# Graph convolution's exact-adjacency path: TensorE transposes of the bf16 adjacency in place of DMA transposes, with the branch condition revised

A Trainium2 kernel in raw Bass, reviewed for correctness before it was run.

## The reference

~~~python
import numpy as np
import jax
import jax.numpy as jnp
def _softmax(x, axis=-1):
    return jax.nn.softmax(x, axis=axis)
def _gelu(x):
    return jax.nn.gelu(x, approximate=True)
def _silu(x):
    return jax.nn.silu(x)
def _sigmoid(x):
    return jax.nn.sigmoid(x)
def _layernorm(x, axis=-1, eps=1e-05):
    m = jnp.mean(x, axis=axis, keepdims=True)
    v = jnp.var(x, axis=axis, keepdims=True)
    return (x - m) / jnp.sqrt(v + eps)
def _scatter_add(tgt, idx, src, axis=0):
    return tgt.at[idx].add(src)
def _segment_sum(src, seg, n):
    return jax.ops.segment_sum(src, seg, n)
kernel_name = 'mk_adj_preln_d2_adj_r2_608ef7'
def setup_inputs(seed: int=0):
    np.random.seed(seed)
    _w = jnp.asarray
    def _rec_inputs():
        import jax
        import jax.numpy as jnp
        _gk = jax.random.key(seed)
        x = -0.0002928 + 1 * jax.random.normal(jax.random.fold_in(_gk, 1), (4096, 256), jnp.float32)
        _a = jax.random.bernoulli(jax.random.fold_in(_gk, 2), 0.000976562, (4096, 4096))
        _a = jnp.logical_or(_a, jnp.swapaxes(_a, -1, -2))
        _a = jnp.logical_or(_a, jnp.eye(4096, dtype=bool))
        _af = _a.astype(jnp.float32)
        adj = _af
        return (x, adj)
    x, adj = _rec_inputs()
    def _L0_gnn_setup():
        import jax, jax.numpy as jnp
        import numpy as np
        N = 4096
        D = 256
        L = 2
        NEG_SLOPE = 0.01
        def _gat_layer(x, W, adj):
            proj = x @ W
            Wh, Ws = jnp.split(proj, 2, axis=-1)
            scores = Wh @ Ws.T
            a = jax.nn.softmax(scores, axis=-1) * adj
            out = a @ Wh
            out = out + x
            return jax.nn.leaky_relu(out, NEG_SLOPE)
        key = jax.random.key(seed)
        k1, k2, k3 = jax.random.split(key, 3)
        inputs = jax.random.normal(k1, (N, D), dtype=jnp.float32)
        adj = jax.random.randint(k2, (N, N), 0, 2).astype(jnp.float32)
        W_stack = jax.random.normal(k3, (L, D, 2 * D), dtype=jnp.float32) * (1.0 / np.sqrt(D))
        return {'inputs': inputs, 'adj': adj, 'W_stack': W_stack}
    _L0_gnn_all = _L0_gnn_setup()
    _L0_gnn_in = {k: v for k, v in _L0_gnn_all.items() if k in ('W_stack',)}
    del _L0_gnn_all
    def _L1_gnn_setup():
        import jax, jax.numpy as jnp
        import numpy as np
        N = 4096
        IN_C = 256
        OUT_C = 256
        key = jax.random.key(seed)
        k1, k2, k3 = jax.random.split(key, 3)
        adj_matrix = jax.random.uniform(k1, (N, N), dtype=jnp.float32)
        x = jax.random.uniform(k2, (N, IN_C), dtype=jnp.float32)
        weight = jax.random.uniform(k3, (IN_C, OUT_C), dtype=jnp.float32) / 4 - 0.125
        return {'x': x, 'adj_matrix': adj_matrix, 'weight': weight}
    _L1_gnn_all = _L1_gnn_setup()
    _L1_gnn_in = {k: v for k, v in _L1_gnn_all.items() if k in ('weight',)}
    del _L1_gnn_all
    return {'x': x, 'adj': adj, 'L0_gnn_W_stack': _L0_gnn_in['W_stack'], 'L1_gnn_weight': _L1_gnn_in['weight']}
def reference(x, adj, L0_gnn_W_stack, L1_gnn_weight):
    import jax
    import jax.numpy as jnp
    def _L0_gnn_ref(inputs, adj, W_stack):
        import jax, jax.numpy as jnp
        import numpy as np
        N = 4096
        D = 256
        L = 2
        NEG_SLOPE = 0.01
        def _gat_layer(x, W, adj):
            proj = x @ W
            Wh, Ws = jnp.split(proj, 2, axis=-1)
            scores = Wh @ Ws.T
            a = jax.nn.softmax(scores, axis=-1) * adj
            out = a @ Wh
            out = out + x
            return jax.nn.leaky_relu(out, NEG_SLOPE)
        x = inputs
        for l in range(W_stack.shape[0]):
            x = _gat_layer(x, W_stack[l], adj)
        return x
    def _L1_gnn_ref(x, adj_matrix, weight):
        import jax, jax.numpy as jnp
        import numpy as np
        N = 4096
        IN_C = 256
        OUT_C = 256
        n = adj_matrix.shape[0]
        deg = jnp.sum(adj_matrix, axis=1)
        dinv = (deg + 1.0) ** (-0.5)
        aug = dinv[:, None] * (adj_matrix + jnp.eye(n, dtype=adj_matrix.dtype)) * dinv[None, :]
        return jax.nn.relu(aug @ x @ weight)
    h = jnp.maximum(_layernorm(x, axis=-1), 0.0)
    x = x + _L0_gnn_ref(h, adj, L0_gnn_W_stack)
    h = jnp.maximum(_layernorm(x, axis=-1), 0.0)
    x = x + _L1_gnn_ref(h, adj, L1_gnn_weight)
    return x
_drawn_inputs = setup_inputs
def setup_inputs(seed=0):
    import zlib
    import numpy as np
    out = dict(_drawn_inputs(seed))
    spreads = {}
    factors = {'L0_gnn_W_stack': 3.848}
    for name, (base, spread) in spreads.items():
        noise = np.random.default_rng([zlib.crc32(name.encode()), seed]).standard_normal(out[name].shape)
        drawn = base * np.exp(spread * noise) if base else spread * noise
        out[name] = jnp.asarray(drawn.astype(out[name].dtype))
    for name, factor in factors.items():
        out[name] = (out[name] * factor).astype(out[name].dtype)
    return out
~~~

## The kernel before

This version passed the check below.

Parts that the change does not touch are left out, as marked.

~~~python
from contextlib import ExitStack
import concourse.bass as bass
from concourse import mybir
def gnn_kernel(nc, x, adj, w_stack, w_conv, out):
    f32 = mybir.dt.float32
    f32r = mybir.dt.float32r
    bf16 = mybir.dt.bfloat16
    ALU = mybir.AluOpType
    ACT = mybir.ActivationFunctionType
    AX = mybir.AxisListType
    ds = bass.ds
    P = 128
    N, D = x.shape
    LAYERS = w_stack.shape[0]
    TILES = N // P
    DH = D // P
    CW = 512
    CHUNKS = N // CW
    TPC = CW // P
    AW = 1024
    PIECES = N // AW
    CPP = AW // CW
    GROUPS = 4
    TPG = TILES // GROUPS
    EPS = 1e-5
    SLOPE = 0.01
    LEAD = 2
    COUNT_OWN_AT = (1, 3)
    COUNT_AT = (5, 7)
    COMPARE_AT = (0, 1, 3, 5)
# ... lines 31 to 33 left out
    with ctx:
        def sem(name):
            return ctx.enter_context(nc.semaphore(name))
        h_dram = nc.dram_tensor("h_dram", ((LAYERS + 1) * N, D), f32).ap()
        x1_dram = nc.dram_tensor("x1_dram", (N, D), f32).ap()
        adj_bf_dram = nc.dram_tensor("adj_bf_dram", (PIECES, N, AW), bf16).ap()
        wht_dram = nc.dram_tensor("wht_dram", (TILES * P, 2 * DH * P), f32).ap()
        def sb(name, shape, dt, scope=ctx):
            return scope.enter_context(nc.sbuf_tensor(name, shape, dt))
        ln_scope = ExitStack()
        x_all = sb("x_all", [P, TILES, D], f32, ln_scope)
        ln_scope.close()
        wh_lo = sb("wh_lo", [P, TILES, D], f32r)
        wh_hi = sb("wh_hi", [P, TILES, D], f32r)
        pt = sb("pt", [P, 2, 2, CW], f32r)
        pt_hi, pt_lo = pt[:, :, 0, :], pt[:, :, 1, :]
        ident = sb("ident", [P, P], f32)
        inexact = sb("inexact", [P, TILES * PIECES], f32)
        inexact_row = sb("inexact_row", [P, 1], f32)
        inexact_most = sb("inexact_most", [P, 1], f32)
        inexact_flag = sb("inexact_flag", [P, 1], mybir.dt.int32)
        deg_part = sb("deg_part", [P, TILES, PIECES], f32)
        stats = sb("stats", [P, TILES, 6], f32)
        mean2 = sb("mean2", [P, TILES], f32)
        variance = sb("variance", [P, TILES], f32)
        radicand = sb("radicand", [P, 2, TILES], f32)
        root = sb("root", [P, 2, TILES], f32)
        inv_root = sb("inv_root", [P, 2, TILES], f32)
        ln_scale = sb("ln_scale", [P, TILES], f32)
        ln_bias = sb("ln_bias", [P, TILES], f32)
        layer_scope = ExitStack()
        ws_hi = sb("ws_hi", [P, DH, N], f32r, layer_scope)
        ws_lo = sb("ws_lo", [P, DH, N], f32r, layer_scope)
        adj_ring = sb("adj_ring", [P, PIECES, AW], f32, layer_scope)
        wht = sb("wht", [P, 2, 2, DH, P], f32r, layer_scope)
        proj_scope = ExitStack()
# ... lines 70 to 81 left out
        S = sb("S", [P, 2, N], f32, attn_scope)
# ... lines 83 to 85 left out
        x_in = sb("x_in", [P, 2, D], f32, attn_scope)
        x1_out = sb("x1_out", [P, 2, D], f32, attn_scope)
        adj_bf = sb("adj_bf", [P, 2, AW], bf16, attn_scope)
        chunk_max = sb("chunk_max", [P, 2, CHUNKS], f32, attn_scope)
        neg_max = sb("neg_max", [P, 2], f32, attn_scope)
        exp_sum = sb("exp_sum", [P, 2, CHUNKS], f32, attn_scope)
        row_sum = sb("row_sum", [P, 2], f32, attn_scope)
        inv_sum = sb("inv_sum", [P, 2], f32, attn_scope)
        attn_scope.close()
        layer_scope.close()
        conv_scope = ExitStack()
        x1 = sb("x1", [P, TILES, D], f32, conv_scope)
        adj_t = sb("adj_t", [P, 2, TILES, P], bf16, conv_scope)
        v_raw = sb("v_raw", [P, DH, D], f32, conv_scope)
        v_hi = sb("v_hi", [P, DH, D], f32r, conv_scope)
        v_lo = sb("v_lo", [P, DH, D], f32r, conv_scope)
        gch = sb("gch", [P, 2, TPC, D], f32, conv_scope)
        gt_hi = sb("gt_hi", [P, 2, DH, CW], f32r, conv_scope)
        gt_lo = sb("gt_lo", [P, 2, DH, CW], f32r, conv_scope)
        adj_tile = sb("adj_tile", [P, 2, N], f32, conv_scope)
        conv_y = sb("conv_y", [P, 3, D], f32, conv_scope)
        conv_out = sb("conv_out", [P, 2, D], f32, conv_scope)
        conv_scope.close()
        bank = [ctx.enter_context(nc.psum_tensor(f"bank{b}", [P, CW], f32)) for b in range(8)]
        SCORE_BANKS, TURN_BANKS, ACC_BANKS = bank[0:4], bank[4:6], bank[6:8]
        HT_BANKS, WH_BANKS, WS_BANKS, NAT_BANKS = bank[0:2], bank[2:4], bank[4:6], bank[6:8]
        G_BANKS = bank[2:4], bank[4:6]
        ident_zeroed, ident_ready = sem("ident_zeroed"), sem("ident_ready")
        x_landed = [sem(f"x_landed{g}") for g in range(GROUPS)]
        x1_landed = [sem(f"x1_landed{i}") for i in range(CHUNKS)]
        x1_ready, x1_stored = sem("x1_ready"), [sem(f"x1_stored{p}") for p in range(2)]
        stats_ready, tile_stats_ready = sem("stats_ready"), sem("tile_stats_ready")
        compared, bf_stored = sem("compared"), [sem(f"bf_stored{p}") for p in range(2)]
        inexact_row_ready, inexact_most_ready = sem("inexact_row_ready"), sem("inexact_most_ready")
        flag_ready = sem("flag_ready")
        adj_t_landed, adj_t_copied = [sem(f"adj_t_landed{p}") for p in range(2)], sem("adj_t_copied")
        radicand_ready, root_ready, ln_step = sem("radicand_ready"), sem("root_ready"), sem("ln_step")
        ln_coef_ready, h0_ready = sem("ln_coef_ready"), sem("h0_ready")
        w_landed, w_hi_ready, w_lo_ready = sem("w_landed"), sem("w_hi_ready"), sem("w_lo_ready")
        hch_landed = [sem(f"hch_landed{p}") for p in range(2)]
        ht_turned, ht_hi_ready, ht_lo_ready = sem("ht_turned"), sem("ht_hi_ready"), sem("ht_lo_ready")
        proj_made, proj_hi_ready, proj_lo_ready = sem("proj_made"), sem("proj_hi_ready"), sem("proj_lo_ready")
        nat_turned, nat_hi_copied, nat_lo_copied = sem("nat_turned"), sem("nat_hi_copied"), sem("nat_lo_copied")
        wt_stored = [sem(f"wt_stored{p}") for p in range(2)]
        wht_landed = [sem(f"wht_landed{p}") for p in range(2)]
        hres_landed = [sem(f"hres_landed{p}") for p in range(2)]
        adj_landed = [sem(f"adj_landed{q}") for q in range(PIECES)]
        scores_made, scores_copied, neg_max_ready = sem("scores_made"), sem("scores_copied"), sem("neg_max_ready")
        exp_done, masked, deg_counted = sem("exp_done"), sem("masked"), sem("deg_counted")
        turned, pt_hi_ready, pt_lo_ready = sem("turned"), sem("pt_hi_ready"), sem("pt_lo_ready")
        accumulated, acc_free = sem("accumulated"), sem("acc_free")
        row_sum_ready, inv_sum_ready, h_next_ready, tile_finished = sem("row_sum_ready"), sem("inv_sum_ready"), sem("h_next_ready"), sem("tile_finished")
        h_stored = [sem(f"h_stored{p}") for p in range(2)]
# ... lines 139 to 145 left out
        CONV = LAYERS * TILES
        H0_STORES = 16 * CHUNKS // 2
        PAIR = 2
        def first(i):
            return isinstance(i, int) and i == 0
        def rows(ap, start, tiles):
            return ap[ds(start, tiles * P), :].rearrange("(t p) d -> p t d", p=P)
        def three_passes(pe, acc, stationary, moving, start, stop):
            (s_hi, s_lo), (m_hi, m_lo) = stationary, moving
            pe.matmul(acc, s_hi, m_hi, start=start, stop=False)
            pe.matmul(acc, s_hi, m_lo, start=False, stop=False)
            return pe.matmul(acc, s_lo, m_hi, start=False, stop=stop)
        def by_adjacency(engine, exact, general):
            engine.wait_ge(flag_ready, 1)
            changed = engine.value_load(inexact_flag[0:1, 0:1], min_val=0, max_val=AW)
            with engine.If(changed == 1):
                exact()
            with engine.Else():
                general()
        block = ctx.enter_context(nc.Block())
        @block.sync
        def _(sp):
            for g in range(GROUPS):
                sp.dma_start(x_all[:, g * TPG:(g + 1) * TPG, :],
                             rows(x, g * TPG * P, TPG)).then_inc(x_landed[g], 16)
            with sp.Fori(0, LAYERS) as l:
                def load_chunk(i, par, i2=None):
                    if i2 is not None:
# ... lines 174 to 181 left out
                def load_adj(t, q):
                    sp.dma_start(adj_ring[:, q, :], adj[ds(t * P, P), q * AW:(q + 1) * AW]
                                 ).then_inc(adj_landed[q], 16)
                def load_wht(t, par):
# ... lines 186 to 191 left out
                def store_bf(t, q):
                    sp.wait_ge(deg_counted, (l * TILES + t) * CHUNKS + (q + 1) * CPP)
                    sp.dma_start(adj_bf_dram[q, ds(t * P, P), :], adj_bf[:, q % 2, :]
                                 ).then_inc(bf_stored[q % 2], 16)
                def store_wt(i, par):
# ... lines 197 to 214 left out
                with sp.Fori(0, CHUNKS // 2 - 1) as i2:
                    for par in range(2):
                        proj_step(i2 * 2 + par, par, i2, True)
                for par in range(2):
                    proj_step(CHUNKS - PAIR + par, par, None, False)
                for p in range(2):
                    sp.wait_ge(wt_stored[p], (l + 1) * (16 * 2 * DH * CHUNKS // 2))
# ... lines 222 to 227 left out
                def ahead(t, par, more):
                    g = l * TILES + t
                    if more:
                        sp.wait_ge(scores_made, g * CHUNKS + CHUNKS)
                        load_wht(t + 2, par)
                    for q in range(PIECES):
                        sp.wait_ge(compared, g * CHUNKS + (q + 1) * CPP)
                        load_adj(t + 1, q)
                        if q == 1:
# ... lines 237 to 241 left out
                    store_bf(t + 1, 1)
                with sp.Fori(0, TILES // 2 - 1) as t2:
                    for par in range(2):
                        ahead(t2 * 2 + par, par, True)
                ahead(TILES - PAIR, 0, False)
                for q in range(2, PIECES):
                    store_bf(TILES - 1, q)
            sp.wait_ge(scores_made, LAYERS * TILES * CHUNKS)
            for p in range(2):
                sp.wait_ge(x1_stored[p], LAYERS * (16 * TILES // 2) + 16 - 16 * TPC // 2)
            def load_x1(i):
                sp.dma_start(x1[:, i * TPC:(i + 1) * TPC, :], rows(x1_dram, i * CW, TPC)
                             ).then_inc(x1_landed[i], 16)
            load_x1(0)
            sp.dma_start(v_raw[:], w_conv.rearrange("(k p) n -> p k n", p=P)).then_inc(v_landed, 16)
            for i in range(1, CHUNKS - 1):
                load_x1(i)
            def load_turned(t, par, q):
                sp.dma_start_transpose(adj_t[:, par, q * AW // P:(q + 1) * AW // P, :],
                                       adj_bf_dram[q, ds(t * P, P), :]).then_inc(adj_t_landed[par], 16)
            for p in range(2):
                sp.wait_ge(bf_stored[p], LAYERS * (16 * TILES * PIECES // 2))
            for q in range(PIECES):
                load_turned(0, 0, q)
            for p in range(2):
                sp.wait_ge(x1_stored[p], LAYERS * (16 * TILES // 2) + 16)
            load_x1(CHUNKS - 1)
            for q in range(PIECES):
                load_turned(1, 1, q)
            for p in range(2):
                sp.wait_ge(h_stored[p], H0_STORES + LAYERS * (16 * TILES // 2))
            def conv_exact():
                with sp.Fori(0, TILES // 2 - 1) as t2:
                    for par in range(2):
                        for q in range(PIECES):
                            sp.wait_ge(adj_t_copied, (t2 * 2 + par) * PIECES + q + 1)
                            load_turned(t2 * 2 + par + PAIR, par, q)
            def conv_general():
                for par in range(2):
                    sp.dma_start(adj_tile[:, par, :], adj[par * P:(par + 1) * P, :]
                                 ).then_inc(adj_tile_landed[par], 16)
                with sp.Fori(0, TILES // 2 - 1) as t2:
                    for par in range(2):
                        sp.wait_ge(turned, (CONV + t2 * 2 + par) * CHUNKS + CHUNKS)
                        sp.dma_start(adj_tile[:, par, :], adj[ds((t2 * 2 + par + PAIR) * P, P), :]
                                     ).then_inc(adj_tile_landed[par], 16)
            by_adjacency(sp, conv_exact, conv_general)
            for p in range(2):
                sp.wait_ge(out_stored[p], 16 * TILES // 2)
        @block.gpsimd
        def _(pool):
            pool.memset(ident[:], 0.0).then_inc(ident_zeroed, 1)
            pool.wait_ge(ident_zeroed, 1)
            pool.affine_select(out=ident[:], in_=ident[:], compare_op=ALU.not_equal, fill=1.0, base=0,
                               pattern=[[-1, P]], channel_multiplier=1).then_inc(ident_ready, 1)
            with pool.Fori(0, LAYERS) as l:
                with pool.Fori(0, TILES // 2) as t2:
                    for par in range(2):
                        g = l * TILES + t2 * 2 + par
                        for c in range(CHUNKS):
                            q, part = c // CPP, c % CPP
                            if part == 0:
                                pool.wait_ge(adj_landed[q], (g + 1) * 16)
                            pool.wait_ge(exp_done, g * CHUNKS + c + 1)
                            s = S[:, par, c * CW:(c + 1) * CW]
                            pool.tensor_tensor(s, s, adj_ring[:, q, part * CW:(part + 1) * CW],
                                               ALU.mult).then_inc(masked, 1)
            pool.wait_ge(inexact_row_ready, 1)
            pool.partition_all_reduce(inexact_most[:], inexact_row[:], P, bass.bass_isa.ReduceOp.max
                                      ).then_inc(inexact_most_ready, 1)
        @block.scalar
        def _(act):
            for g in range(GROUPS):
# ... lines 315 to 318 left out
                for par in range(2):
                    chunk = g * 2 + par
                    with act.Fori(chunk * TPC, (chunk + 1) * TPC) as t:
                        act.activation(x_all[:, ds(t, 1), :], x_all[:, ds(t, 1), :], ACT.Relu,
                                       bias=ln_bias[:, ds(t, 1)], scale=ln_scale[:, ds(t, 1)]
# ... lines 324 to 329 left out
            def turned_hi(n, par):
                act.wait_ge(turned, n + 1)
                act.copy(pt_hi[:, par, :], TURN_BANKS[par][:, :]).then_inc(pt_hi_ready, 1)
            with act.Fori(0, LAYERS) as l:
                act.wait_ge(w_landed, (l + 1) * 16)
                act.copy(w_hi[:], w_raw[:]).then_inc(w_hi_ready, 1)
                def ht_hi_part(i, par):
                    for half in range(DH):
                        act.wait_ge(ht_turned, (l * CHUNKS + i) * DH + half + 1)
                        act.copy(ht_hi[:, par, half, :], HT_BANKS[half][:, :]).then_inc(ht_hi_ready, 1)
                def proj_hi_part(i, par, i2, m):
                    act.wait_ge(proj_made, (l * CHUNKS + i) * 4 + m + 1)
                    if m < DH:
                        if m == 0 and not first(i2):
                            act.wait_ge(wt_stored[par], (l * (CHUNKS // 2) + i2) * (16 * 2 * DH))
                        act.copy(wt_hi[:, par, m, :], WH_BANKS[m][:, :]).then_inc(proj_hi_ready, 1)
                    else:
                        act.copy(ws_hi[:, m - DH, ds(i * CW, CW)], WS_BANKS[m - DH][:, :]
# ... lines 348 to 374 left out
                def count_degree(t, q):
                    g = l * TILES + t
                    act.wait_ge(adj_landed[q], (g + 1) * 16)
                    if not (first(t) and q < 2):
                        act.wait_ge(compared, g * CHUNKS + (q - 1) * CPP)
                        act.wait_ge(bf_stored[q % 2], g * (16 * PIECES // 2) + (q // 2) * 16)
                    act.activation(adj_bf[:, q % 2, :], adj_ring[:, q, :], ACT.Copy,
                                   accum_out=deg_part[:, ds(t, 1), q:q + 1]
                                   ).then_inc(deg_counted, CPP)
                def store_h(t, par):
                    act.wait_ge(h_next_ready, l * TILES + t + 1)
# ... lines 386 to 388 left out
                    act.dma_start(x1_dram[ds(t * P, P), :], x1_out[:, par, :]).then_inc(x1_stored[par], 16)
                def step(t, par, more, before):
                    n = (l * TILES + t) * CHUNKS
                    for c in range(CHUNKS):
# ... lines 393 to 421 left out
                for p in range(2):
                    act.wait_ge(bf_stored[p], (l + 1) * (16 * TILES * PIECES // 2))
                act.wait_ge(x1_ready, (l + 1) * TILES)
                store_h(TILES - 1, 1)
# ... lines 426 to 432 left out
            act.wait_ge(v_landed, 16)
            act.copy(v_hi[:], v_raw[:]).then_inc(v_hi_ready, 1)
            act.wait_ge(ln_coef_ready, GROUPS + 1)
            act.wait_ge(x1_landed[0], 16)
            normalise(0, 0)
            def gt_hi_part(i, par):
                for half in range(DH):
                    act.wait_ge(gt_turned, i * DH + half + 1)
                    act.copy(gt_hi[:, par, half, :], HT_BANKS[half][:, :]).then_inc(gt_hi_ready, 1)
            def conv_proj_step(i, par, more):
                if more >= 1:
# ... lines 444 to 446 left out
                for b in range(2):
                    act.wait_ge(conv_proj_made, i * 2 + b + 1)
                    act.copy(wh_hi[:, ds(i * TPC + 2 * b, 2), :],
                             G_BANKS[par][b][:, :].rearrange("p (t d) -> p t d", d=D)).then_inc(conv_proj_hi, 1)
            gt_hi_part(0, 0)
            act.wait_ge(x1_landed[1], 16)
            normalise(1, 1)
            for i in range(PAIR):
                act.wait_ge(x1_landed[i + 2], 16)
                conv_proj_step(i, i, 2)
            for i in range(2 * PAIR, CHUNKS):
                act.wait_ge(x1_landed[i], 16)
            with act.Fori(1, CHUNKS // 2 - 1) as i2:
                for par in range(2):
                    conv_proj_step(i2 * 2 + par, par, 2)
            for par in range(2):
                conv_proj_step(CHUNKS - PAIR + par, par, 1 - par)
            def store_out(t, par):
                act.wait_ge(conv_out_ready, t + 1)
                act.dma_start(out[ds(t * P, P), :], conv_out[:, par, :]).then_inc(out_stored[par], 16)
            def copy_turned(t, par, t2, q):
                if q == 0:
                    act.wait_ge(adj_t_landed[par], (t2 + 1) * (16 * PIECES))
                act.wait_ge(accumulated, CONV * CHUNKS + (t * PIECES + q - 1) * CPP)
                act.copy(pt[:, q % 2].rearrange("p a (j n) -> p (a j) n", n=P),
                         adj_t[:, par, q * AW // P:(q + 1) * AW // P, :]).then_inc(adj_t_copied, 1)
            def exact_step(t, par, t2, more, before):
                for q in range(PIECES):
                    copy_turned(t, par, t2, q)
                    if q == 2 and before:
                        store_out(t - 1, 1 - par)
            def general_step(t, par, t2, more, before):
                for c in range(CHUNKS):
                    if c < CHUNKS - 1 or more:
                        turned_hi((CONV + t) * CHUNKS + c + 1, (c + 1) % 2)
                    if c == 3 and before:
                        store_out(t - 1, 1 - par)
            def over_tiles(step):
                for par in range(2):
                    step(par, par, 0, True, par == 1)
                with act.Fori(1, TILES // 2 - 1) as t2:
                    for par in range(2):
                        step(t2 * 2 + par, par, t2, True, True)
                for par in range(2):
                    step(TILES - PAIR + par, par, TILES // 2 - 1, par == 0, True)
                store_out(TILES - 1, 1)
            def conv_general():
                turned_hi(CONV * CHUNKS, 0)
                over_tiles(general_step)
            by_adjacency(act, lambda: over_tiles(exact_step), conv_general)
        @block.vector
        def _(dve):
            done = [0]
            def ln_link(ins):
                done[0] += 1
                ins.then_inc(ln_step, 1)
                dve.wait_ge(ln_step, done[0])
            def coefficients(n, tiles, conv):
                mean_e, mean_o, sq_e, sq_o = (stats[:, tiles, s] for s in (1, 4, 2, 5))
                var = variance[:, tiles]
                ln_link(dve.tensor_tensor(mean2[:, tiles], mean_e, mean_o, ALU.add))
                ln_link(dve.tensor_tensor(var, mean_e, mean_o, ALU.subtract))
# ... lines 509 to 531 left out
            for g in range(GROUPS):
                dve.wait_ge(x_landed[g], 16)
                with dve.Fori(g * TPG, (g + 1) * TPG) as t:
                    dve.bn_stats(stats[:, ds(t, 1), :], x_all[:, ds(t, 1), :]).then_inc(stats_ready, 1)
                dve.wait_ge(stats_ready, (g + 1) * TPG)
                coefficients(g + 1, slice(g * TPG, (g + 1) * TPG), False)
            dve.memset(inexact[:, 0:PIECES], 0.0).then_inc(acc_free, 2)
            dve.memset(inexact_row[:], 0.0).then_inc(tile_finished, 1)
            for p in range(2):
                dve.memset(inexact[:, PIECES + p:PIECES + p + 1], 0.0).then_inc(x1_stored[p], 16)
            def turned_lo(n, par):
                dve.wait_ge(turned, n + 1)
# ... lines 544 to 546 left out
            with dve.Fori(0, LAYERS) as l:
# ... lines 548 to 581 left out
                def copy_scores(t, par, c):
# ... lines 583 to 587 left out
                    if c == CHUNKS - 1:
                        dve.wait_ge(scores_copied, n + 1)
                        dve.tensor_reduce(neg_max[:, par:par + 1], chunk_max[:, par, :], AX.X, ALU.max,
                                          negate=True).then_inc(neg_max_ready, 1)
                def sum_rows(t, par):
                    g = l * TILES + t
# ... lines 594 to 598 left out
                def finish_tile(t, par, t2):
                    g = l * TILES + t
                    dve.wait_ge(accumulated, (g + 1) * CHUNKS)
                    dve.wait_ge(inv_sum_ready, g + 1)
                    dve.wait_ge(hres_landed[par], (l * (TILES // 2) + t2 + 1) * 32)
# ... lines 604 to 616 left out
                def compare(t, q):
# ... lines 618 to 621 left out
                    dve.scalar_tensor_tensor(piece, piece, 1.0, adj_bf[:, q % 2, :], ALU.mult, ALU.not_equal,
                                             accum_out=inexact[:, ds(t * PIECES + q, 1)]
                                             ).then_inc(compared, CPP)
                def step(t, par, t2, more, before):
                    n = (l * TILES + t) * CHUNKS
                    for c in range(CHUNKS):
# ... lines 628 to 681 left out
            def finish_out(t, par, t2):
                dve.wait_ge(accumulated, (CONV + t + 1) * CHUNKS)
                dve.tensor_tensor(conv_y[:, 0:1, :], ACC_BANKS[par][:, 0:D].rearrange("p (t d) -> p t d", d=D),
                                  wh_hi[:, ds(t, 1), :].bitcast(f32), ALU.add).then_inc(acc_free, 1)
                dve.wait_ge(acc_free, CONV + t + 3)
                dve.tensor_tensor(conv_y[:, 1:2, :], conv_y[:, 0:1, :], wh_lo[:, ds(t, 1), :].bitcast(f32),
                                  ALU.add).then_inc(conv_step, 1)
# ... lines 689 to 694 left out
                dve.tensor_tensor(conv_out[:, par:par + 1, :], conv_y[:, 2:3, :], x1[:, ds(t, 1), :],
                                  ALU.add).then_inc(conv_out_ready, 1)
            def exact_step(t, par, t2, more, before):
                if before:
                    finish_out(t - 1, 1 - par, t2 if par else t2 - 1)
            def general_step(t, par, t2, more, before):
                for c in range(CHUNKS):
                    if c < CHUNKS - 1 or more:
                        turned_lo((CONV + t) * CHUNKS + c + 1, (c + 1) % 2)
                    if c == 1 and before:
                        finish_out(t - 1, 1 - par, t2 if par else t2 - 1)
            def over_tiles(step):
                for t in range(2 * PAIR):
                    step(t, t % 2, t // 2, True, t > 0)
# ... lines 709 to 713 left out
                finish_out(TILES - 1, 1, TILES // 2 - 1)
            def conv_general():
                turned_lo(CONV * CHUNKS, 0)
                over_tiles(general_step)
            by_adjacency(dve, lambda: over_tiles(exact_step), conv_general)
        @block.tensor
        def _(pe):
            def turn(par, c, src):
                b = c % 2
                for j in range(TPC):
                    ins = pe.transpose(TURN_BANKS[b][:, j * P:(j + 1) * P],
                                       src[:, par, c * CW + j * P:c * CW + (j + 1) * P], ident[:])
                ins.then_inc(turned, 1)
            def multiply(n, par, c, g):
                if c == 0:
# ... lines 729 to 731 left out
                for j in range(TPC):
                    k = c * TPC + j
                    col = slice(j * P, (j + 1) * P)
                    ins = three_passes(pe, ACC_BANKS[par][:, 0:D],
                                       (pt_hi[:, b, col], pt_lo[:, b, col]),
                                       (wh_hi[:, k, :], wh_lo[:, k, :]), k == 0, k == TILES - 1)
                ins.then_inc(accumulated, 1)
            pe.wait_ge(ident_ready, 1)
            with pe.Fori(0, LAYERS) as l:
                def turn_h(i, par, i2):
# ... lines 742 to 744 left out
                    for half in range(DH):
                        for j in range(TPC):
                            ins = pe.transpose(HT_BANKS[half][:, j * P:(j + 1) * P],
                                               hch[:, par, j, half * P:(half + 1) * P], ident[:])
                        ins.then_inc(ht_turned, 1)
                def project(i, par, m):
                    dst = (WH_BANKS + WS_BANKS)[m]
                    for half in range(DH):
                        col = slice(m * P, (m + 1) * P)
                        ins = three_passes(pe, dst[:, :], (w_hi[:, half, col], w_lo[:, half, col]),
                                           (ht_hi[:, par, half, :], ht_lo[:, par, half, :]),
                                           half == 0, half == DH - 1)
                    ins.then_inc(proj_made, 1)
                def turn_wh(i, par, part, tile, banks):
                    for b in range(2):
                        for jj in range(2):
                            j = 2 * b + jj
                            for half in range(DH):
                                ins = pe.transpose(banks[b][:, jj * D + half * P:jj * D + (half + 1) * P],
                                                   tile[:, par, half, j * P:(j + 1) * P].bitcast(f32), ident[:])
                        ins.then_inc(nat_turned, 1)
                def proj_step(i, par, i2, more):
                    G = l * CHUNKS + i
# ... lines 768 to 791 left out
                for par in range(2):
                    proj_step(CHUNKS - PAIR + par, par, CHUNKS // 2 - 1, par == 0)
                def make_scores(t, par, c, t2, wait=True):
                    n = (l * TILES + t) * CHUNKS + c
                    if wait:
# ... lines 797 to 800 left out
                    for half in range(DH):
                        ins = three_passes(pe, SCORE_BANKS[c % 4][:, :],
                                           (wht[:, par, 0, half, :], wht[:, par, 1, half, :]),
                                           (ws_hi[:, half, key], ws_lo[:, half, key]),
                                           half == 0, half == DH - 1)
                    ins.then_inc(scores_made, 1)
                def step(t, par, t2, more):
                    g = l * TILES + t
                    n = g * CHUNKS
# ... lines 810 to 830 left out
                turn(0, 0, S)
                with pe.Fori(0, TILES // 2 - 1) as t2:
                    for par in range(2):
                        step(t2 * 2 + par, par, t2, 2)
                for par in range(2):
                    step(TILES - PAIR + par, par, TILES // 2 - 1, 1 - par)
            def turn_g(i, par):
                pe.wait_ge(gch_ready, (i + 1) * TPC)
                if not first(i):
                    pe.wait_ge(gt_lo_ready, i * DH)
                for half in range(DH):
                    for j in range(TPC):
                        ins = pe.transpose(HT_BANKS[half][:, j * P:(j + 1) * P],
                                           gch[:, par, j, half * P:(half + 1) * P], ident[:])
                    ins.then_inc(gt_turned, 1)
            def conv_proj_step(i, par, more):
                if more:
                    turn_g(i + 1, 1 - par)
                pe.wait_ge(gt_lo_ready, (i + 1) * DH)
                if not (isinstance(i, int) and i < 2):
                    pe.wait_ge(conv_proj_lo, (i - 1) * 2)
                for j in range(TPC):
                    for half in range(DH):
                        col = slice(j * P, (j + 1) * P)
                        ins = three_passes(pe, G_BANKS[par][j // 2][:, (j % 2) * D:(j % 2 + 1) * D],
                                           (gt_hi[:, par, half, col], gt_lo[:, par, half, col]),
                                           (v_hi[:, half, :], v_lo[:, half, :]), half == 0, half == DH - 1)
                    if j % 2:
                        ins.then_inc(conv_proj_made, 1)
            turn_g(0, 0)
            pe.wait_ge(v_lo_ready, 1)
            for par in range(2):
                conv_proj_step(par, par, True)
            with pe.Fori(1, CHUNKS // 2 - 1) as i2:
                for par in range(2):
                    conv_proj_step(i2 * 2 + par, par, True)
            for par in range(2):
                conv_proj_step(CHUNKS - PAIR + par, par, par == 0)
            def multiply_exact(t, par, q):
                if q == 0:
                    pe.wait_ge(acc_free, CONV + t + 1)
                pe.wait_ge(adj_t_copied, t * PIECES + q + 1)
                acc = ACC_BANKS[par][:, 0:D]
                for j in range(AW // P):
                    k = q * (AW // P) + j
                    turned_tile = pt[:, q % 2, j // TPC, (j % TPC) * P:(j % TPC + 1) * P]
                    pe.matmul(acc, turned_tile, wh_hi[:, k, :], start=k == 0, stop=False)
                    ins = pe.matmul(acc, turned_tile, wh_lo[:, k, :], start=False, stop=k == TILES - 1)
                ins.then_inc(accumulated, CPP)
            def exact_step(t, par, t2, more):
                for q in range(PIECES):
                    multiply_exact(t, par, q)
            def general_step(t, par, t2, more):
                n = (CONV + t) * CHUNKS
                for c in range(CHUNKS):
                    if c < CHUNKS - 1:
                        turn(par, c + 1, adj_tile)
                    elif more:
                        pe.wait_ge(adj_tile_landed[1 - par], (t2 + par + 1) * 16)
                        turn(1 - par, 0, adj_tile)
                    multiply(n + c, par, c, CONV + t)
            def over_tiles(step):
                with pe.Fori(0, TILES // 2 - 1) as t2:
                    for par in range(2):
                        step(t2 * 2 + par, par, t2, True)
                for par in range(2):
                    step(TILES - PAIR + par, par, TILES // 2 - 1, par == 0)
            def conv_exact():
                pe.wait_ge(conv_proj_lo, 2 * CHUNKS)
                over_tiles(exact_step)
            def conv_general():
                pe.wait_ge(adj_tile_landed[0], 16)
                pe.wait_ge(conv_proj_lo, 2 * CHUNKS)
                turn(0, 0, adj_tile)
                over_tiles(general_step)
            by_adjacency(pe, conv_exact, conv_general)
_INS = ['x', 'adj', 'L0_gnn_W_stack', 'L1_gnn_weight']
def kernel(**inputs):
    import numpy as _np
    import concourse.bacc as _bacc
    from concourse import mybir as _mybir
    from concourse.bass_utils import run_bass_kernel_spmd as _run
    nc = _bacc.Bacc("TRN2", target_bir_lowering=False, num_devices=1)
    arrays, args = {}, []
    for name in _INS:
        a = _np.ascontiguousarray(inputs[name])
        arrays[f"in_{name}_dram"] = a
        args.append(nc.dram_tensor(f"in_{name}_dram", a.shape, _mybir.dt.from_np(a.dtype), kind="ExternalInput").ap())
    shape = inputs['x'].shape
    out = nc.dram_tensor("out_dram", shape, _mybir.dt.float32, kind="ExternalOutput").ap()
# ... lines 921 to 924 left out
~~~

## The change

When the adjacency survives rounding to bf16 unchanged, the final convolution should use the bf16 copy directly and need only two matmul passes. The change loads each bf16 row tile with one plain DMA and transposes it on TensorE, eight 128-column blocks to a PSUM bank viewed as bf16. ScalarE then widens each turned bank into `pt` for the matmuls, with turns running one piece ahead of the multiplies. The exact branch is now chosen when the count of changed elements is zero.

~~~diff
--- before.py
+++ after.py
@@ -47,8 +47,9 @@
         wh_hi = sb("wh_hi", [P, TILES, D], f32r)
         pt = sb("pt", [P, 2, 2, CW], f32r)
         pt_hi, pt_lo = pt[:, :, 0, :], pt[:, :, 1, :]
         ident = sb("ident", [P, P], f32)
+        ident_bf = sb("ident_bf", [P, P], bf16)
         inexact = sb("inexact", [P, TILES * PIECES], f32)
         inexact_row = sb("inexact_row", [P, 1], f32)
         inexact_most = sb("inexact_most", [P, 1], f32)
         inexact_flag = sb("inexact_flag", [P, 1], mybir.dt.int32)
@@ -94,9 +95,9 @@
         attn_scope.close()
         layer_scope.close()
         conv_scope = ExitStack()
         x1 = sb("x1", [P, TILES, D], f32, conv_scope)
-        adj_t = sb("adj_t", [P, 2, TILES, P], bf16, conv_scope)
+        adj_bf_tile = sb("adj_bf_tile", [P, 2, PIECES, AW], bf16, conv_scope)
         v_raw = sb("v_raw", [P, DH, D], f32, conv_scope)
         v_hi = sb("v_hi", [P, DH, D], f32r, conv_scope)
         v_lo = sb("v_lo", [P, DH, D], f32r, conv_scope)
         gch = sb("gch", [P, 2, TPC, D], f32, conv_scope)
@@ -107,19 +108,21 @@
         conv_out = sb("conv_out", [P, 2, D], f32, conv_scope)
         conv_scope.close()
         bank = [ctx.enter_context(nc.psum_tensor(f"bank{b}", [P, CW], f32)) for b in range(8)]
         SCORE_BANKS, TURN_BANKS, ACC_BANKS = bank[0:4], bank[4:6], bank[6:8]
+        TURN_BF = [b[:, :].bitcast(bf16) for b in TURN_BANKS]
         HT_BANKS, WH_BANKS, WS_BANKS, NAT_BANKS = bank[0:2], bank[2:4], bank[4:6], bank[6:8]
         G_BANKS = bank[2:4], bank[4:6]
-        ident_zeroed, ident_ready = sem("ident_zeroed"), sem("ident_ready")
+        ident_zeroed, ident_ready, ident_bf_ready = sem("ident_zeroed"), sem("ident_ready"), sem("ident_bf_ready")
         x_landed = [sem(f"x_landed{g}") for g in range(GROUPS)]
         x1_landed = [sem(f"x1_landed{i}") for i in range(CHUNKS)]
         x1_ready, x1_stored = sem("x1_ready"), [sem(f"x1_stored{p}") for p in range(2)]
         stats_ready, tile_stats_ready = sem("stats_ready"), sem("tile_stats_ready")
         compared, bf_stored = sem("compared"), [sem(f"bf_stored{p}") for p in range(2)]
         inexact_row_ready, inexact_most_ready = sem("inexact_row_ready"), sem("inexact_most_ready")
         flag_ready = sem("flag_ready")
-        adj_t_landed, adj_t_copied = [sem(f"adj_t_landed{p}") for p in range(2)], sem("adj_t_copied")
+        adj_bf_landed = [sem(f"adj_bf_landed{p}") for p in range(2)]
+        bf_turned, bf_copied = sem("bf_turned"), sem("bf_copied")
         radicand_ready, root_ready, ln_step = sem("radicand_ready"), sem("root_ready"), sem("ln_step")
         ln_coef_ready, h0_ready = sem("ln_coef_ready"), sem("h0_ready")
         w_landed, w_hi_ready, w_lo_ready = sem("w_landed"), sem("w_hi_ready"), sem("w_lo_ready")
         hch_landed = [sem(f"hch_landed{p}") for p in range(2)]
@@ -157,9 +160,9 @@
             return pe.matmul(acc, s_lo, m_hi, start=False, stop=stop)
         def by_adjacency(engine, exact, general):
             engine.wait_ge(flag_ready, 1)
             changed = engine.value_load(inexact_flag[0:1, 0:1], min_val=0, max_val=AW)
-            with engine.If(changed == 1):
+            with engine.If(changed == 0):
                 exact()
             with engine.Else():
                 general()
         block = ctx.enter_context(nc.Block())
@@ -255,28 +258,25 @@
             load_x1(0)
             sp.dma_start(v_raw[:], w_conv.rearrange("(k p) n -> p k n", p=P)).then_inc(v_landed, 16)
             for i in range(1, CHUNKS - 1):
                 load_x1(i)
-            def load_turned(t, par, q):
-                sp.dma_start_transpose(adj_t[:, par, q * AW // P:(q + 1) * AW // P, :],
-                                       adj_bf_dram[q, ds(t * P, P), :]).then_inc(adj_t_landed[par], 16)
+            def load_bf_tile(t, par):
+                sp.dma_start(adj_bf_tile[:, par, :, :], adj_bf_dram[:, ds(t * P, P), :].rearrange("q p n -> p q n")
+                             ).then_inc(adj_bf_landed[par], 16)
             for p in range(2):
                 sp.wait_ge(bf_stored[p], LAYERS * (16 * TILES * PIECES // 2))
-            for q in range(PIECES):
-                load_turned(0, 0, q)
+            load_bf_tile(0, 0)
             for p in range(2):
                 sp.wait_ge(x1_stored[p], LAYERS * (16 * TILES // 2) + 16)
             load_x1(CHUNKS - 1)
-            for q in range(PIECES):
-                load_turned(1, 1, q)
+            load_bf_tile(1, 1)
             for p in range(2):
                 sp.wait_ge(h_stored[p], H0_STORES + LAYERS * (16 * TILES // 2))
             def conv_exact():
                 with sp.Fori(0, TILES // 2 - 1) as t2:
                     for par in range(2):
-                        for q in range(PIECES):
-                            sp.wait_ge(adj_t_copied, (t2 * 2 + par) * PIECES + q + 1)
-                            load_turned(t2 * 2 + par + PAIR, par, q)
+                        sp.wait_ge(bf_turned, (t2 * 2 + par) * PIECES + PIECES)
+                        load_bf_tile(t2 * 2 + par + PAIR, par)
             def conv_general():
                 for par in range(2):
                     sp.dma_start(adj_tile[:, par, :], adj[par * P:(par + 1) * P, :]
                                  ).then_inc(adj_tile_landed[par], 16)
@@ -293,8 +293,10 @@
             pool.memset(ident[:], 0.0).then_inc(ident_zeroed, 1)
             pool.wait_ge(ident_zeroed, 1)
             pool.affine_select(out=ident[:], in_=ident[:], compare_op=ALU.not_equal, fill=1.0, base=0,
                                pattern=[[-1, P]], channel_multiplier=1).then_inc(ident_ready, 1)
+            pool.wait_ge(ident_ready, 1)
+            pool.tensor_copy(ident_bf[:], ident[:]).then_inc(ident_bf_ready, 1)
             with pool.Fori(0, LAYERS) as l:
                 with pool.Fori(0, TILES // 2) as t2:
                     for par in range(2):
                         g = l * TILES + t2 * 2 + par
@@ -463,38 +465,42 @@
                 conv_proj_step(CHUNKS - PAIR + par, par, 1 - par)
             def store_out(t, par):
                 act.wait_ge(conv_out_ready, t + 1)
                 act.dma_start(out[ds(t * P, P), :], conv_out[:, par, :]).then_inc(out_stored[par], 16)
-            def copy_turned(t, par, t2, q):
-                if q == 0:
-                    act.wait_ge(adj_t_landed[par], (t2 + 1) * (16 * PIECES))
-                act.wait_ge(accumulated, CONV * CHUNKS + (t * PIECES + q - 1) * CPP)
-                act.copy(pt[:, q % 2].rearrange("p a (j n) -> p (a j) n", n=P),
-                         adj_t[:, par, q * AW // P:(q + 1) * AW // P, :]).then_inc(adj_t_copied, 1)
-            def exact_step(t, par, t2, more, before):
+            def copy_bf(t, q):
+                act.wait_ge(bf_turned, t * PIECES + q + 1)
+                act.copy(pt[:, q % 2].rearrange("p a n -> p (a n)"),
+                         TURN_BF[q % 2]).then_inc(bf_copied, 1)
+            def exact_step(t, par, more, before):
                 for q in range(PIECES):
-                    copy_turned(t, par, t2, q)
-                    if q == 2 and before:
+                    if q < PIECES - 1:
+                        copy_bf(t, q + 1)
+                    elif more:
+                        copy_bf(t + 1, 0)
+                    if q == 1 and before:
                         store_out(t - 1, 1 - par)
-            def general_step(t, par, t2, more, before):
+            def general_step(t, par, more, before):
                 for c in range(CHUNKS):
                     if c < CHUNKS - 1 or more:
                         turned_hi((CONV + t) * CHUNKS + c + 1, (c + 1) % 2)
                     if c == 3 and before:
                         store_out(t - 1, 1 - par)
             def over_tiles(step):
                 for par in range(2):
-                    step(par, par, 0, True, par == 1)
+                    step(par, par, True, par == 1)
                 with act.Fori(1, TILES // 2 - 1) as t2:
                     for par in range(2):
-                        step(t2 * 2 + par, par, t2, True, True)
-                for par in range(2):
-                    step(TILES - PAIR + par, par, TILES // 2 - 1, par == 0, True)
+                        step(t2 * 2 + par, par, True, True)
+                for par in range(2):
+                    step(TILES - PAIR + par, par, par == 0, True)
                 store_out(TILES - 1, 1)
+            def conv_exact():
+                copy_bf(0, 0)
+                over_tiles(exact_step)
             def conv_general():
                 turned_hi(CONV * CHUNKS, 0)
                 over_tiles(general_step)
-            by_adjacency(act, lambda: over_tiles(exact_step), conv_general)
+            by_adjacency(act, conv_exact, conv_general)
         @block.vector
         def _(dve):
             done = [0]
             def ln_link(ins):
@@ -865,12 +871,17 @@
                 for par in range(2):
                     conv_proj_step(i2 * 2 + par, par, True)
             for par in range(2):
                 conv_proj_step(CHUNKS - PAIR + par, par, par == 0)
-            def multiply_exact(t, par, q):
+            def turn_bf(par, q):
+                for j in range(AW // P):
+                    ins = pe.transpose(TURN_BF[q % 2][:, j * P:(j + 1) * P],
+                                       adj_bf_tile[:, par, q, j * P:(j + 1) * P], ident_bf[:])
+                ins.then_inc(bf_turned, 1)
+            def multiply_bf(t, par, q):
                 if q == 0:
                     pe.wait_ge(acc_free, CONV + t + 1)
-                pe.wait_ge(adj_t_copied, t * PIECES + q + 1)
+                pe.wait_ge(bf_copied, t * PIECES + q + 1)
                 acc = ACC_BANKS[par][:, 0:D]
                 for j in range(AW // P):
                     k = q * (AW // P) + j
                     turned_tile = pt[:, q % 2, j // TPC, (j % TPC) * P:(j % TPC + 1) * P]
@@ -878,9 +889,14 @@
                     ins = pe.matmul(acc, turned_tile, wh_lo[:, k, :], start=False, stop=k == TILES - 1)
                 ins.then_inc(accumulated, CPP)
             def exact_step(t, par, t2, more):
                 for q in range(PIECES):
-                    multiply_exact(t, par, q)
+                    if q < PIECES - 1:
+                        turn_bf(par, q + 1)
+                    elif more:
+                        pe.wait_ge(adj_bf_landed[1 - par], (t2 + par + 1) * 16)
+                        turn_bf(1 - par, 0)
+                    multiply_bf(t, par, q)
             def general_step(t, par, t2, more):
                 n = (CONV + t) * CHUNKS
                 for c in range(CHUNKS):
                     if c < CHUNKS - 1:
@@ -895,9 +911,12 @@
                         step(t2 * 2 + par, par, t2, True)
                 for par in range(2):
                     step(TILES - PAIR + par, par, TILES // 2 - 1, par == 0)
             def conv_exact():
+                pe.wait_ge(ident_bf_ready, 1)
+                pe.wait_ge(adj_bf_landed[0], 16)
                 pe.wait_ge(conv_proj_lo, 2 * CHUNKS)
+                turn_bf(0, 0)
                 over_tiles(exact_step)
             def conv_general():
                 pe.wait_ge(adj_tile_landed[0], 16)
                 pe.wait_ge(conv_proj_lo, 2 * CHUNKS)
~~~

## The check

The check is the build for the chip, then a run in the instruction-level simulator with its race detector on. The run must end, and the outputs must be finite and agree with the reference within bounds. The ways it can end:

A. it passes
B. a data race: two accesses to the same memory (SBUF, PSUM or DRAM) that nothing orders, a PSUM bank conflict among them
C. a semaphore race: a wait that different increments can meet, or an increment or clear that is not ordered with a wait and can change what the wait sees
D. deadlock or hang: instructions wait on each other for ever, whether the build finds the cycle, the simulator stops, or the run times out
E. NaN or inf turns up in an output or on the way
F. wrong values: finite, but they differ from the reference by more than the check allows
G. a read of memory that was never written or still holds another tile's data, or an access out of bounds
H. the build refuses the kernel: no space, an operand or instruction that the hardware rules do not allow, or a check of the builder such as low-precision accumulation
I. the chip stops the program with an error

## The review, before the run

**Which branch runs.** `compare` accumulates `not_equal` results, and `value_load` allows 0 to AW, so the flag looks like a count. A 0/1 adjacency gives 0. The earlier `changed == 1` would then have taken the general branch. `changed == 0` now executes the exact branch, so that branch needs a full trace.

**`adj_bf_tile`.**
- It has the size (16 KiB per partition) and position of the old `adj_t`, so its overlap with `ws_lo` is unchanged. The wait on `scores_made` still covers that.
- DRAM reads follow the full `bf_stored` waits.
- Source and destination are both [128, 4, 1024].
- Reuse: SP waits for `bf_turned` to reach 4t+4 before it loads tile t+2. Turn (t,q) is increment 4t+q+1, so all four pieces have been read.
- Landing: step t waits `(t2 + par + 1) * 16` on the other parity. For par 0 the next tile is that parity's load number t2+1; for par 1 it is number t2+2. Both match.
- Each parity totals 16 loads, or 256, which equals the largest wait (t=29 and t=30). Only one load per semaphore is in flight.

**TURN banks 4 and 5.**
- `G_BANKS[1]` shares them. `pe.wait_ge(conv_proj_lo, 2 * CHUNKS)` precedes `turn_bf(0, 0)`.
- Turn (t,q+1) overwrites the bank read by copy (t,q-1). The preceding `multiply_bf(t, q-1)` waited for `bf_copied` at 4t+q, which is that copy.
- At q=0 the multiply of (t-1,3) waited 4t. At q=3, turn (t+1,0) follows a wait of 4t+3. Both are enough.
- ScalarE reads only after `bf_turned` reaches 4t+q+1, so PE and ScalarE never meet in a bank.

**`pt`, the place of least trust.** The old copy waited on `accumulated`; `copy_bf` does not.
- Slot q%2 was last read by multiply (t,q-2). PE issues turn (t,q) after that multiply and completes in order, so the `bf_turned` increment implies the reads ended.
- The general path's `turned_hi` relies on the same ordering.
- ScalarE now also writes the low half that VectorE wrote during attention. VectorE's write, PE's multiply, `bf_turned` and the copy form a chain.

**Accumulators.**
- `acc_free` starts at 2 and gains one per tile, so CONV+t+1 means tile t-2 was drained.
- Each tile adds 4×CPP = 8 = CHUNKS to `accumulated`, which matches `finish_out`.

**VectorE.** Its exact step now runs `finish_out` back to back on `conv_y`. `store_out(t-1)` waits for `conv_out_ready` before ScalarE issues copy (t,3). That copy gates multiply (t,3), which gates `finish_out(t)`. Reuse is ordered by semaphores.

**Deadlock.** `store_out(t-1)` needs tile t-1 accumulated, which needs only copies up to (t-1,3), already issued. The last tile omits the next turn on PE and the matching copy on ScalarE. All calls of the ScalarE steps use the new signature.

**Layout.** The out tile's partition is the neighbour index. Flat column j*128 in `pt` matches `[j // TPC, (j % TPC) * P]`, and k = q*8+j matches `wh_hi[:, k, :]`.

**Dtypes.**
- Input, identity and output of the transpose are all bf16. The Trainium skill's PSUM page allows transposes to write the input dtype, and unit-step runs of 128 on 4-byte boundaries land each element correctly.
- Eight blocks of 256 bytes fill exactly 2 KiB.
- ScalarE may read bf16 from PSUM.
- `ident_bf` is copied after `ident_ready` and waited on by PE.

**Numerics.** Adjacency values are exact in bf16 and f32r, so the low adjacency term is zero. The hi and lo features are both multiplied.

**Residual doubts.** `.bitcast(bf16)` changes element size, unlike the visible f32r/f32 bitcasts. `ident_bf` adds 256 bytes per partition to every phase, and some projection and attention allocations are not shown, so the space peak cannot be fully computed. The code computing the flag is hidden too; if it reads nonzero, the general branch still gives a right result.

Chances: A 82%, B 4%, C 1%, D 2%, E 1%, F 2%, G 2%, H 5%, I 1%.

Forecast: A

## The result

The version passed the check.

## Why

The pass settles two things. The build accepts both arms, including the bf16 view `b[:, :].bitcast(bf16)` of a PSUM bank and the extra `ident_bf`. The arm taken in the run showed no race, hang or wrong value.

Which arm that was is inferred. `compare` accumulates `ALU.not_equal` results over a 0/1 adjacency, which bf16 holds exactly. If the lines left out pass that count through to `inexact_flag`, it is 0, and `with engine.If(changed == 0):` takes the exact arm. On the same inference the version before took its general arm. Its pass then says little about its DMA-transpose path.

**Turn banks.** PE writes `TURN_BF[q % 2]` and ScalarE reads it. The copy waits `act.wait_ge(bf_turned, t * PIECES + q + 1)`.

In the other direction, PE issues turn (0,0), turn (0,1), multiply (0,0), turn (0,2). Turn (0,2) reuses the bank of turn (0,0). Multiply (0,0) has already passed `pe.wait_ge(bf_copied, t * PIECES + q + 1)` at 1, so the copy out of that bank is finished. A lead of two turns would put turn (0,2) ahead of that wait and race with ScalarE's read.

**`pt`.** `copy_bf` has no wait on `accumulated`. Copy (0,2) rewrites the slot that multiply (0,0) read. It waits for `bf_turned` at 3, raised by turn (0,2), which follows multiply (0,0) on PE. The Trainium skill, on the TensorE page, says matmuls complete in program order, and a transpose is a matmul in transpose mode. The order of `turn_bf` before `multiply_bf`, with a lead of exactly one, together with the waits on `bf_copied` and `bf_turned`, is therefore what orders both buffers.

**`adj_bf_tile`.** SP reloads a parity only after `sp.wait_ge(bf_turned, (t2 * 2 + par) * PIECES + PIECES)`, when all four pieces of the old tile are turned. Waiting for `+ 1`, as the old per-piece code did for its first piece, would let a whole-tile load overwrite three pieces still to be read.

**Counts at the end.** Each parity gets one early load and 15 in the loop, so `adj_bf_landed` ends at 16 × 16 = 256. The last wait is at tile 30 on parity 1: (15 + 0 + 1) × 16 = 256. `step(TILES - PAIR + par, par, TILES // 2 - 1, par == 0)` passes `more` false for tile 31. Without that guard PE would wait for (15 + 1 + 1) × 16 = 272 on parity 0. SP, already past its last load, would never supply it, and PE would hang.

**First use of the banks.** `G_BANKS` shares banks 4 and 5. `pe.wait_ge(conv_proj_lo, 2 * CHUNKS)` stands before `turn_bf(0, 0)`. That this count also implies ScalarE's high-half reads are over rests on VectorE lines left out; the general arm uses the same wait.

**Layout and numbers.** Eight blocks of 128 bf16 columns make 1024 elements, exactly one 2 KiB bank. The copy lays them flat over both halves of `pt[:, q % 2]`. Block j is read back at `j // TPC, (j % TPC) * P` and paired with `wh_hi[:, k, :]`, where k = q × 8 + j. The values 0 and 1 survive bf16 and f32r, so two passes over the high and low features suffice.

Not run: an adjacency that bf16 changes, and any version with one of these waits removed. Nothing shown says whether the kernel became faster.

## On a chip

A simulator pass does not show that the chip's 2-byte PSUM transposes and bf16 PSUM reads behave as modelled. The Trainium skill, on the PSUM page, supports this form: unit step, even runs and 4-byte boundaries put each element at its own address, and ScalarE may read any dtype there. No chip run is shown, and speed is open.

## The review in hindsight

The forecast was right. The deciding step was the `pt` paragraph: "PE issues turn (t,q) after that multiply and completes in order, so the `bf_turned` increment implies the reads ended." The dropped wait on `accumulated` looks like the likeliest fault. The review replaced it with an order that the code does supply; just before, it had checked the banks by counting `bf_copied`.

The landing counts, with 256 as both the total and the largest wait, and the note that the last tile omits the next turn closed the hang at the last tile.

Two small flaws are real. "ScalarE now also writes the low half that VectorE wrote during attention" presents this as new, but the old `copy_turned` also wrote all of `pt[:, q % 2]`. The conclusion stands. For banks 4 and 5, the review said the `conv_proj_lo` wait precedes the first turn, but did not say that ScalarE's earlier reads are covered only through lines left out.

The chance kept for a refused build was fair: the element-size-changing `.bitcast(bf16)` and the space peak could not be settled from the lines printed, and only the build closed them.

## What to carry to other kernels

When a change drops a wait, look for another semaphore that already implies it, write out the issue order of the engine that raises it, and check that the increment comes from an instruction that completes after the earlier work: TensorE matmuls complete in program order, but DMAs on one queue need not. In a pipeline that runs one stage ahead over two buffers, count the lead: the order that makes a lead of one safe does not cover a lead of two. Check the last trip on every engine, since a look-ahead that is not cut off there can wait for a load that never comes. When a change flips a branch condition, an earlier pass may have exercised only the other arm, so trace the newly taken one in full.
